# A change to a kernel

A Trainium2 kernel in raw Bass. Each change is traced through the code before it is run; then its result is given, and at the end why.

## The inputs

The reference program's inputs, by name, type and shape:

~~~text
x: float32 [4, 1024, 1024]
ctx_1024: float32 [4, 1024, 512]
L0_xattn_Wq: float32 [128, 512]
L0_xattn_bq: float32 [128]
L0_xattn_Wk: float32 [128, 512]
L0_xattn_bk: float32 [128]
L0_ffn_gate_w: float32 [32, 1024]
L0_ffn_gate_b: float32 [32]
L0_ffn_w_gate: float32 [32, 1024, 512]
L0_ffn_b_gate: float32 [32, 512]
L0_ffn_w_up: float32 [32, 1024, 512]
L0_ffn_b_up: float32 [32, 512]
L0_ffn_w_down: float32 [32, 512, 1024]
L0_ffn_b_down: float32 [32, 1024]
~~~

## The kernel

This version passes the check below. Parts that the changes do not touch are left out, as marked.

~~~python
from contextlib import ExitStack
import concourse.bass as bass
from concourse import mybir
ALU = mybir.AluOpType
ACT = mybir.ActivationFunctionType
AX_X = mybir.AxisListType.X
F32 = mybir.dt.float32
F16 = mybir.dt.float16
I32 = mybir.dt.int32
U32 = mybir.dt.uint32
P = 128
EPS = 1e-5
# ... lines 13 to 15 left out
LO, HI = 0, 1
PASSES = ((HI, HI), (HI, LO), (LO, HI))
S_ROWS = 256.0
# ... lines 19 to 25 left out
    def __init__(self, sem, base=0):
        self.sem, self.base, self.n = sem, base, 0
# ... lines 28 to 32 left out
def alone(eng, sem, value, passed):
    eng.wait_ge(sem, value)
    eng.sem_inc(passed, 1)
def guarded(eng, cond, body):
    if cond is None or cond is True:
        body()
    elif cond is not False:
        with eng.If(cond):
            body()
def at(nc, value, most):
    if isinstance(value, int):
        return bass.ds(value, 1)
    return bass.ds(nc.s_assert_within(value, 0, most, skip_runtime_bounds_check_because="guarded by the loops"), 1)
def xattn_moe_kernel(nc, x, ctx_in, Wq, bq, Wk, bk, gate_w, gate_b, w_gate, b_gate, w_up, b_up,
                     w_down, b_down, acc):
    B, L, H = x.shape
    C = ctx_in.shape[2]
    D = Wq.shape[0]
    E, _, I = w_gate.shape
    T = B * L
    NT = L // P
    KH, KC, KI = H // P, C // P, I // P
    HALF = 512
    assert L == H == 1024 and D == P and acc.shape[0] == T + P
    SLOTS = E * T
    NCHUNK = 3 * KH * I // CHUNK
    MAXT = 256
# ... lines 60 to 62 left out
    xn_tab = nc.dram_tensor("xn_tab", (T + P, 2 * H), F16, kind="Internal").ap()
    xn_rows = xn_tab.rearrange("(n p) h -> n p h", p=P)
    slots = nc.dram_tensor("slots", (SLOTS + 2 * P, 4), I32, kind="Internal").ap()
    with ExitStack() as whole:
# ... lines 67 to 69 left out
        W = whole.enter_context(nc.sbuf_tensor("W", [P, 2, 2, NCHUNK * CHUNK], F16))
        stage = whole.enter_context(nc.sbuf_tensor("stage", [P, RING, CHUNK], F32))
# ... lines 72 to 74 left out
        idxg = whole.enter_context(nc.sbuf_tensor("idxg", [P, 4], I32))
        xg = whole.enter_context(nc.sbuf_tensor("xg", [P, 2 * H], F16))
        s_idxg = whole.enter_context(nc.semaphore("gather_idx_in"))
        s_xg = whole.enter_context(nc.semaphore("rows_gathered"))
# ... lines 79 to 86 left out
        def cut_hi(act, e, par, c):
            act.wait_ge(s_stage[c % RING], 32 * e + 16 * (c // RING) + 16)
            act.activation(W[:, par, HI, c * CHUNK:(c + 1) * CHUNK], stage[:, c % RING, :], ACT.Copy, scale=S_W).then_inc(s_whi, 1)
        def cut_lo(dve, e, par, c):
            dve.wait_ge(s_whi, NCHUNK * e + c + 1)
            dve.scalar_tensor_tensor(out=W[:, par, LO, c * CHUNK:(c + 1) * CHUNK], in0=stage[:, c % RING, :], scalar=S_W,
                                     in1=W[:, par, HI, c * CHUNK:(c + 1) * CHUNK], op0=ALU.mult, op1=ALU.subtract).then_inc(s_wlo, 1)
        attention_and_routing(nc, locals())
        experts(nc, locals())
def attention_and_routing(nc, g):
    B, L, H, C, D, E, T = g["B"], g["L"], g["H"], g["C"], g["D"], g["E"], g["T"]
    NT, KH, KC, HALF, SLOTS, MAXT = g["NT"], g["KH"], g["KC"], g["HALF"], g["SLOTS"], g["MAXT"]
    x_rows, acc_rows, xn_rows, slots = g["x_rows"], g["acc_rows"], g["xn_rows"], g["slots"]
    ident, tile_start, slot_row = g["ident"], g["tile_start"], g["slot_row"]
    ctx_in, acc, xn_tab = g["ctx_in"], g["acc"], g["xn_tab"]
    W, stage, NCHUNK, s_wlo = g["W"], g["stage"], g["NCHUNK"], g["s_wlo"]
    with ExitStack() as ctx:
        def sb(name, shape, dt):
            return ctx.enter_context(nc.sbuf_tensor(name, shape, dt))
        def psum(name, shape, dt):
            return ctx.enter_context(nc.psum_tensor(name, shape, dt))
# ... lines 108 to 116 stand in the diff
        before = sb("before", [P, P], F32)
        upto = sb("upto", [E, E], F32)
        ones = sb("ones", [P, P], F32)
        WT = sb("WT", [P, 2, KC, D], F32)
        gateT = sb("gateT", [P, KH, E], F32)
        bqk = sb("bqk", [P, 2], F32)
        gb = sb("gb", [P, E], F32)
# ... lines 124 to 136 left out
        sc = sb("sc", [P, 2], F32)
# ... lines 138 to 159 left out
        assert B % 2 == 0 and L * KC == NT * C == NCHUNK * CHUNK - KH * L and CHUNK == 2 * H == 2 * L
        W_flat = W[:, :, :, :].rearrange("p a b c -> p a (b c)")
        AT = W_flat[:, :, 0:2 * KH * L].rearrange("p a (c k l) -> p a c k l", c=2, k=KH)
        cxT = W_flat[:, 0, 2 * KH * L:].bitcast(F32).rearrange("p (c l) -> p c l", c=KC)
        cx = W_flat[:, 1, 2 * KH * L:].bitcast(F32).rearrange("p (t c) -> p t c", t=NT)
        x1 = stage[:, 0, :].rearrange("p (t h) -> p t h", t=2)
        qk = stage[:, 1, :].rearrange("p (w l) -> p w l", w=2)
        prob = stage[:, 2, 0:L]
        xs = stage[:, 2, L:]
# ... lines 169 to 183 stand in the diff
        s_ctx = sem("ctx_in")
        s_past = sem("waits_passed")
        s_small = sem("small_in")
        s_const = sem("consts")
        s_padfill = sem("pad_filled")
        s_padout = sem("pad_stored")
        s_ready = sem("dve_consts")
# ... lines 191 to 195 left out
        s_cT = sem("ctx_transposed")
        s_cTev = sem("ctxT_evacuated")
        s_qk = sem("qk_done")
        s_qkev = sem("qk_evacuated")
        s_E = sem("energy_done")
        s_nmx = sem("negmax_ready")
        s_exp = sem("exp_done")
# ... lines 203 to 217 stand in the diff
        s_hi2 = sem("ln2_hi")
        s_lo2 = sem("ln2_lo")
        s_x2T = sem("ln2_transposed")
        s_x2Tev = sem("ln2T_evacuated")
        s_lgt = sem("logits_done")
        s_lgev = sem("logits_read")
        s_nv0 = sem("top1_ready")
# ... lines 225 to 237 left out
        CTX_STEPS = range(2, 2 + NT // 2)
        def batch(bk):
            return bk[0] + bk[1]
        def following(bk):
            return bk[0], bk[1] + 1
        def per(n, bk, offset):
# ... lines 244 to 249 stand in the diff
            if bk is None:
                return None
            if s >= lag:
                return (bk, s - lag) if s - lag < NT else None
            return None if first(bk) else ((bk[0], bk[1] - 1), NT + s - lag)
        def par(bk):
            b = batch(bk)
            return slice(b % 2, b % 2 + 1) if isinstance(b, int) else at(nc, b % 2, 1)
        def schedule(eng, step, prepare):
# ... lines 259 to 263 left out
            for b in range(B - 1):
                more = b < B - 2
                for s in range(2, NT):
                    step(s, (b, 1), (b, 0), more)
                for s in range(2):
                    step(s, (b, 2), (b, 1), more)
            for s in range(2, NT + 2):
                step(s, None, (B - 1, 0), None)
        def beside_product(s, b1, b2, more):
            return b1 is not None and b2 is not None and lagged(b2, s, 1) is not None and more is not False
        def product_of(s, b1):
            return psE if b1 is None and s % 2 else psM
        @block.sync
        def _(sp):
            for t in range(2):
                sp.sem_inc(s_xnout[t], 16)
            def load_x(dst, sems, b, t):
                sp.dma_start(dst[:, t % 2, :], x_rows[at(nc, b, B - 1), t].rearrange("o p h -> (o p) h")).then_inc(sems[t % 2], 16)
            def load_ctx(b):
                sp.dma_start(cx[:], ctx_in[at(nc, b, B - 1)].rearrange("o (t p) c -> p (o t) c", p=P)).then_inc(s_ctx, 16)
# ... lines 284 to 287 left out
            sp.dma_start(bqk[:, 1:2], g["bk"].rearrange("(d o) -> d o", o=1)).then_inc(s_small, 16)
# ... lines 289 to 300 left out
            sp.dma_start(xn_rows[T // P], zero.bitcast(F16)).then_inc(s_padout, 16)
# ... lines 302 to 307 left out
            def step(s, b1, b2, more):
                if b1 is None and s == 2:
                    for done in (s_xs, s_alo, s_xlo, s_E):
                        sp.wait_ge(done, B * NT)
                    for c in range(RING):
                        g["load_chunk"](sp, 0, c)
                def next_x1():
                    alone(sp, s_xs, tile(b1, s + 1), s_past)
                    if s < NT - 2:
                        load_x(x1, s_x1, batch(b1), s + 2)
                    else:
                        load_x(x1, s_x1, batch(following(b1)), s + 2 - NT)
# ... lines 320 to 327 stand in the diff
                    n = tile(b2, s)
                    sp.wait_ge(s_x2, tile(b2, s + 1))
                    sp.dma_start(acc_rows[bass.ds(n, 1)].rearrange("o p h -> (o p) h"), xr[:, s % 2, :]).then_inc(s_x2out[s % 2], 16)
                    sp.wait_ge(s_lo2, tile(b2, s + 1))
                    sp.dma_start(xn_rows[bass.ds(n, 1)].rearrange("o p h -> (o p) h"),
                                 x2h[:, s % 2].rearrange("p h a -> p (h a)")).then_inc(s_xnout[s % 2], 16)
                    if s < NT - 2 or b1 is not None:
                        alone(sp, s_x2out[s % 2], per(8 * NT, b2, 16 * (s // 2 + 1)), s_past)
                        load_x(xr, s_xr, batch(b2 if s < NT - 2 else following(b2)), (s + 2) % NT)
# ... lines 337 to 340 left out
            for t in range(2):
                sp.wait_ge(s_xnout[t], 16 * (B * NT // 2 + 1))
            for t in range(2):
                sp.wait_ge(s_slotout[t], 16 * TOPK * (B * NT // 2))
            sp.dma_start(g["idxg"][:], slots[0:P, :]).then_inc(g["s_idxg"], 16)
            for t in range(2):
                sp.wait_ge(s_x2out[t], 16 * B * NT // 2)
        @block.gpsimd
        def _(pool):
# ... lines 350 to 375 left out
            def step(s, b1, b2, more):
                if b2 is not None and first(b2) and s == 1:
                    pool.wait_ge(s_padout, 16 * 5)
                if b1 is not None:
                    guarded(pool, more if s < 2 else None, lambda: inverse_root(0, tile(b1, s + 1)))
                done = lagged(b2, s, 2)
                if done:
                    bt, n = done
                    alone(pool, s_pack, tile(bt, n + 1), s_past)
# ... lines 385 to 392 left out
            pool.indirect_dma_start(out=g["xg"][:], out_offset=None, in_=xn_tab[:, :],
                                    in_offset=bass.IndirectOffsetOnAxis(g["idxg"][:, 0:1].bitcast(U32), 0)).then_inc(g["s_xg"], 16)
        @block.scalar
        def _(act):
            for n in range(2 * KC + KH):
                act.wait_ge(s_wT, n + 1)
                if n < 2 * KC:
                    act.activation(WT[:, n // KC, n % KC, :], psT[:, n % 2 * HALF:n % 2 * HALF + D], ACT.Copy).then_inc(s_wTev, 1)
                else:
                    act.activation(gateT[:, n - 2 * KC, :], psT[:, n % 2 * HALF:n % 2 * HALF + E], ACT.Copy).then_inc(s_wTev, 1)
            def context(bk, pair):
                act.wait_ge(s_cT, per(NT // 2, bk, pair + 1))
                act.activation(cxT[:, :, pair * 2 * P:(pair + 1) * 2 * P].rearrange("p c (t q) -> p t c q", t=2),
                               psT[:, :].rearrange("p (t c q) -> p t c q", t=2, c=KC), ACT.Copy).then_inc(s_cTev, 1)
            def prepare():
                for pair in range(NT // 2):
                    context((0, 0), pair)
                act.wait_ge(s_padout, 16 * 5)
            def step(s, b1, b2, more):
                own = more if s < 2 else None
                late = lagged(b2, s, 1)
# ... lines 414 to 436 stand in the diff
                    act.activation(x2h[:, n % 2, :, HI], xs2[:], ACT.Copy, scale=S_ROWS).then_inc(s_hi2, 1)
                    act.wait_ge(s_x2T, tile(bt, n + 1))
                    act.activation(x2T[:], psT[:, :].rearrange("p (k q) -> p k q", q=P), ACT.Copy).then_inc(s_x2Tev, 1)
                    hi_parts()
                    if s in CTX_STEPS:
                        guarded(act, more, lambda: context(following(b1), s - CTX_STEPS[0]))
# ... lines 443 to 462 stand in the diff
                    act.wait_ge(s_xs2, tile(bt, n + 1))
# ... lines 464 to 480 stand in the diff
                                   accum_out=es[:, n % 2:n % 2 + 1]).then_inc(s_ex, 1)
                if b1 is None and 3 <= s < NT:
                    if s == 3:
                        act.wait_ge(s_xm, (B - 1) * NT)
                        act.wait_ge(s_qk, 4 * B)
                    g["cut_hi"](act, 0, 0, s - 3)
# ... lines 487 to 490 left out
        def _(pe):
            pe.wait_ge(s_const, 8)
            pe.wait_ge(s_small, 16 * 6)
            for n in range(2 * KC + KH):
                if n >= 2:
                    pe.wait_ge(s_wTev, n - 1)
                dst = psT[:, n % 2 * HALF:]
                if n < 2 * KC:
                    pe.transpose(dst[:, 0:D], wqk_in[:, n // KC, n % KC * P:(n % KC + 1) * P], ident[:]).then_inc(s_wT, 1)
                else:
                    k = n - 2 * KC
                    pe.transpose(dst[:, 0:E], gate_in[:, k * P:(k + 1) * P], ident[0:E, 0:E]).then_inc(s_wT, 1)
            pe.wait_ge(s_wTev, 2 * KC + KH)
            pe.wait_ge(s_ready, 1)
            def energies(m):
                for h in range(2):
                    op = pe.matmul(psE[:, h * HALF:(h + 1) * HALF], qk[:, 0, m * P:(m + 1) * P],
                                   qk[:, 1, h * HALF:(h + 1) * HALF], start=True, stop=True)
                op.then_inc(s_E, 1)
            def transpose_block(src, done, k):
                op = pe.transpose(psT[:, k * P:(k + 1) * P], src[:, k * P:(k + 1) * P], ident[:])
                if k == KH - 1:
                    op.then_inc(done, 1)
            def transpose_words(src, done):
                for k in range(KH):
                    transpose_block(src, done, k)
            def logits_block(k):
                op = pe.matmul(psR[:, 0:E], x2T[:, k, :], gateT[:, k, :], start=k == 0, stop=k == KH - 1)
                if k == KH - 1:
                    op.then_inc(s_lgt, 1)
            def context(bk, pair):
                if pair == 0:
                    alone(pe, s_ctx, per(16, bk, 16), s_past)
                for t in range(2):
                    for c in range(KC):
                        op = pe.transpose(psT[:, t * HALF + c * P:t * HALF + (c + 1) * P],
                                          cx[:, 2 * pair + t, c * P:(c + 1) * P], ident[:])
                op.then_inc(s_cT, 1)
# ... lines 529 to 538 stand in the diff
                    op.then_inc(s_qk, 1)
                pe.wait_ge(s_qkev, per(4, bk, 4))
                energies(0)
            def prepare():
                for pair in range(NT // 2):
                    if pair:
                        pe.wait_ge(s_cTev, pair)
                    context((0, 0), pair)
                queries_and_keys((0, 0))
            def product(out, bk, t, h, blocks, beside=None):
                for k in blocks:
# ... lines 550 to 568 stand in the diff
                def logits_beside(m):
                    if m == 2:
                        pe.wait_ge(s_x2Tev, tile(bt, n + 1))
                        if n >= 1 or not first(bt):
# ... lines 573 to 604 stand in the diff
                        alone(pe, s_x2, tile(b2, NT), s_past)
                        queries_and_keys(following(b1))
                    guarded(pe, more, next_batch)
                rank(bt, n)
            def rank(bt, n):
                pe.wait_ge(s_mask, tile(bt, n + 1))
                pe.wait_ge(s_seen, tile(bt, n + 1))
                pe.matmul(psQ[:, 0:E], before[:], mask[:, n % 2, :], start=True, stop=False)
                pe.matmul(psQ[:, 0:E], ones[:], seen[:], start=False, stop=True).then_inc(s_rank, 1)
            def step(s, b1, b2, more):
                if beside_product(s, b1, b2, more):
                    both(s, b1, b2, more)
                    return
                own = more if s < 2 else None
                late = lagged(b2, s, 1)
                def next_energies():
                    if s < NT - 1:
                        pe.wait_ge(s_exp, tile(b1, s + 1))
# ... lines 623 to 653 stand in the diff
                    product(product_of(s, b1), b2, s, 1, range(KH // 2))
                if late:
                    pe.wait_ge(s_x2Tev, tile(bt, n + 1))
                    if n >= 1 or not first(bt):
                        pe.wait_ge(s_lgev, tile(bt, n))
# ... lines 659 to 679 stand in the diff
                            if b2 is not None:
                                alone(pe, s_x2, tile(b2, NT), s_past)
                            queries_and_keys(following(b1))
                        guarded(pe, more, next_batch)
                if late:
                    rank(bt, n)
            schedule(pe, step, prepare)
            pe.wait_ge(s_seen, B * NT + 1)
# ... lines 688 to 692 left out
            pe.matmul(psM[0:1, 0:MAXT], ones[0:E, 0:1], ge[:], start=True, stop=True).then_inc(s_tail, 1)
        @block.vector
        def _(dve):
# ... lines 696 to 698 left out
            def layernorm(which, out, src, ready, n):
                v = Tally(s_ln[which], n * 3)
                for h in range(2):
                    v.inc(dve.bn_stats(st[:, h, :], src[:, h * HALF:(h + 1) * HALF]))
                alone(dve, v.sem, v.now(), s_past)
# ... lines 704 to 706 left out
                dve.tensor_scalar(out, src, mv[:, 0:1], rstd[:, which:which + 1], ALU.subtract, ALU.mult).then_inc(ready, 1)
            first = Tally(s_once)
            dve.wait_ge(s_const, 11)
            link(first, dve.tensor_copy(iota_e[:], iota_i[:]))
            link(first, dve.tensor_scalar(ebase[:], iota_e[:], float(T), None, ALU.mult))
            link(first, dve.tensor_copy(iota_t[:], iota_ti[:]))
            link(first, dve.tensor_copy(tok[:], tok_i[:]))
# ... lines 714 to 716 left out
            dve.wait_ge(s_wTev, 2 * KC + KH)
            def queries_and_keys(bk):
                for n in range(4):
                    dve.wait_ge(s_qk, per(4, bk, n + 1))
                    dve.tensor_scalar(qk[:, n // 2, n % 2 * HALF:(n % 2 + 1) * HALF], quarter[n],
                                      bqk[:, n // 2:n // 2 + 1], None, ALU.add).then_inc(s_qkev, 1)
            def step(s, b1, b2, more):
                own = more if s < 2 else None
                def maximum_and_norm():
# ... lines 726 to 728 left out
                    dve.tensor_scalar(nmx[:, 0:1], mx[:, 0:1], -1.0, None, ALU.mult).then_inc(s_nmx, 1)
                    dve.wait_ge(s_x1[s % 2], per(8 * NT, b1, 16 * (s // 2 + 1)))
                    layernorm(0, xs[:], x1[:, s % 2, :], s_xs, tile(b1, s))
                    dve.wait_ge(s_exp, tile(b1, s + 1))
                    link(v, dve.reciprocal(sc[:, 1:2], psm[:, 0:1]))
                    dve.tensor_scalar(sc[:, 0:1], sc[:, 1:2], S_PROB, None, ALU.mult).then_inc(s_sc, 1)
                    assert v.n == 2
# ... lines 736 to 745 stand in the diff
                late, latest = lagged(b2, s, 1), lagged(b2, s, 2)
                if late:
                    bt, n = late
                    dve.wait_ge(s_hi2, tile(bt, n + 1))
                    dve.scalar_tensor_tensor(out=x2h[:, n % 2, :, LO], in0=xs2[:], scalar=S_ROWS, in1=x2h[:, n % 2, :, HI],
                                             op0=ALU.mult, op1=ALU.subtract).then_inc(s_lo2, 1)
                if latest:
# ... lines 753 to 757 left out
                    for k in range(TOPK):
                        v.inc(dve.tensor_tensor_reduce(out=junk[:, k, :], in0=oh[:, j, k, :], in1=rk[:], scale=1.0, scalar=0.0,
                                                       op0=ALU.mult, op1=ALU.add, accum_out=dest_f[:, k:k + 1]))
                    alone(dve, v.sem, v.now(), s_past)
                    if n >= 2 or batch(bt) > 0:
                        dve.wait_ge(s_slotout[j], per(8 * NT * TOPK, bt, 16 * TOPK * (n // 2)))
# ... lines 764 to 766 left out
                    link(v, dve.tensor_scalar(wt[:], ex[:, j, :], er[:], None, ALU.mult))
                    v.inc(dve.tensor_copy(pack[:, j, :, 1].bitcast(F32), wt[:]))
                    v.inc(dve.tensor_scalar(pack[:, j, :, 2].bitcast(F32), wt[:], 1.0 / (S_ACT * S_W), None, ALU.mult))
# ... lines 770 to 773 left out
                    alone(dve, s_pack, tile(bt, n + 1), s_past)
                    assert v.n == 11
                if b1 is not None:
                    guarded(dve, own, lo_parts)
                if late:
# ... lines 779 to 783 left out
                    alone(dve, s_lgev, tile(bt, n + 1), s_past)
                    link(v, dve.max(v8[:, j, :], lg[:]))
                    dve.tensor_scalar(nv0[:, j:j + 1], v8[:, j, 0:1], -1.0, None, ALU.mult).then_inc(s_nv0, 1)
# ... lines 787 to 793 left out
                if b2 is not None and s < NT:
                    dve.wait_ge(s_xr[s % 2], per(8 * NT, b2, 16 * (s // 2 + 1)))
                    dve.wait_ge(s_xm, tile(b2, s + 1))
                    dve.scalar_tensor_tensor(out=xr[:, s % 2, :], in0=product_of(s, b1)[:], scalar=1.0 / (S_ROWS * S_PROB),
                                             in1=xr[:, s % 2, :], op0=ALU.mult, op1=ALU.add).then_inc(s_x2, 1)
                    alone(dve, s_x2, tile(b2, s + 1), s_past)
                    if late:
                        alone(dve, s_x2T, tile(b2, s), s_past)
# ... lines 802 to 804 left out
                if b1 is not None and s == NT - 1:
                    guarded(dve, more, lambda: queries_and_keys(following(b1)))
            schedule(dve, step, lambda: queries_and_keys((0, 0)))
            z = Tally(s_once, first.n)
            dve.wait_ge(s_tail, 1)
            link(z, dve.tensor_copy(ncol[:, 3:4], psQ[0:E, 0:1]))
            link(z, dve.tensor_scalar(ge[:, 0:T // P], iota_t[:, 0:T // P], float(P), ncol[:, 3:4], ALU.mult, ALU.is_lt))
# ... lines 812 to 814 left out
            link(z, dve.tensor_scalar(ncol[:, 1:2], ncol[:, 0:1], -float(P), float(T), ALU.mult, ALU.add))
            dve.wait_ge(s_tail, 2)
            link(z, dve.tensor_copy(ncol[:, 2:3], psR[0:E, 0:1]))
            link(z, dve.tensor_scalar(ge[:], iota_t[:], ncol[:, 2:3], ncol[:, 1:2], ALU.is_ge, ALU.mult))
# ... lines 819 to 824 left out
            link(z, dve.scalar_tensor_tensor(out=rowf[:], in0=iota_t[0:1, :], scalar=float(P), in1=psM[0:1, 0:MAXT],
                                             op0=ALU.mult, op1=ALU.add))
# ... lines 827 to 830 left out
def experts(nc, g):
    H, E, I, T = g["H"], g["E"], g["I"], g["T"]
    KH, KI, HALF, NCHUNK, MAXT = g["KH"], g["KI"], g["HALF"], g["NCHUNK"], g["MAXT"]
# ... lines 834 to 842 left out
    with ExitStack() as ctx:
        def sb(name, shape, dt):
            return ctx.enter_context(nc.sbuf_tensor(name, shape, dt))
        def psum(name, shape, dt):
            return ctx.enter_context(nc.psum_tensor(name, shape, dt))
        def sem(name):
            return ctx.enter_context(nc.semaphore(name))
        bias = sb("bias", [P, 2, 2 * I + H], F32)
        idxg, xg, s_idxg, s_xg = g["idxg"], g["xg"], g["s_idxg"], g["s_xg"]
        idxs = sb("idxs", [P, 4], I32)
        idxs_last = sb("idxs_last", [P, 4], I32)
        xT = sb("xT", [P, KH, P, 2], F16)
# ... lines 855 to 858 left out
        ahl = sb("ahl", [P, I, 2], F16)
        aT = sb("aT", [P, KI, P, 2], F16)
        y = sb("y", [P, H], F32)
        y_last = sb("y_last", [P, H], F32)
        xg_w = xg[:, :].bitcast(F32)
        ahl_w = ahl[:, :, :].rearrange("p i a -> p (i a)").bitcast(F32)
        psG = psum("psG", [P, HALF], F32)
        psU = psum("psU", [P, HALF], F32)
        psX = psum("psX", [P, KH * P], F32)
        psA = psum("psA", [P, KI * P], F32)
        psY = psum("psY", [P, 2 * HALF], F32)
        s_past = sem("waits_passed")
# ... lines 871 to 887 left out
        s_ahi = sem("act_hi")
        s_alo = sem("act_lo")
        s_xTev = sem("xT_evacuated")
# ... lines 891 to 898 left out
        def load_bias(act, e, par):
            for lo, hi, src in ((0, I, g["b_gate"]), (I, 2 * I, g["b_up"]), (2 * I, 2 * I + H, g["b_down"])):
                act.dma_start(bias[:, par, lo:hi], src[at(nc, e, E - 1), :].to_broadcast([P, hi - lo])).then_inc(s_bias, 16)
        def load_slots(sp, dst, i, done):
            row = sp.value_load(slot_row[0:1, at(nc, i, MAXT - 1)], min_val=0, max_val=slots.shape[0] - P)
            sp.dma_start(dst[:], slots[bass.ds(row, P), :]).then_inc(done, 16)
        @block.sync
        def _(sp):
            sp.wait_ge(s_xg, 16)
            load_slots(sp, idxg, 1, s_idxg)
            def step(i, prev_guard):
                alone(sp, s_xg, 16 * i + 32, s_past)
                load_slots(sp, idxg, i + 2, s_idxg)
                def prev():
                    alone(sp, s_added, i, s_past)
                    load_slots(sp, idxs, i - 1, s_idxs)
                guarded(sp, prev_guard, prev)
# ... lines 916 to 926 left out
            alone(sp, s_idxg, 16 * tt + 32, s_past)
        @block.gpsimd
        def _(pool):
            def gather(i):
                alone(pool, s_idxg, 16 * i + 16, s_past)
                pool.indirect_dma_start(out=xg[:], out_offset=None, in_=xn_tab[:, :],
                                        in_offset=bass.IndirectOffsetOnAxis(idxg[:, 0:1].bitcast(U32), 0)).then_inc(s_xg, 16)
            def scatter(i):
                alone(pool, s_y, i + 1, s_past)
# ... lines 936 to 955 left out
            alone(pool, s_y, tt, s_past)
            pool.indirect_dma_start(out=acc[:, :], out_offset=bass.IndirectOffsetOnAxis(idxs_last[:, 0:1].bitcast(U32), 0),
                                    in_=y_last[:], in_offset=None, compute_op=ALU.add).then_inc(s_scat, 16)
            alone(pool, s_xg, 16 * tt + 32, s_past)
            alone(pool, s_scat, 16 * tt, s_past)
        @block.scalar
        def _(act):
            def evac_x(i):
                act.wait_ge(s_X, i + 1)
                act.activation(xT[:].rearrange("p k q a -> p (k q a)").bitcast(F32), psX[:], ACT.Copy).then_inc(s_xTev, 1)
            def evac_a(i):
                act.wait_ge(s_A, i + 1)
                act.activation(aT[:].rearrange("p k q a -> p (k q a)").bitcast(F32), psA[:], ACT.Copy).then_inc(s_aTev, 1)
            def weigh_y(i):
# ... lines 970 to 972 left out
                act.activation(y[:], psY[:], ACT.Copy, scale=idxs[:, 2:3].bitcast(F32)).then_inc(s_y0, 1)
# ... lines 974 to 976 left out
            def step(i, e, par, t0, j, more, later, prev_guard):
                def loads():
                    if j == MIN_TILES - 1:
                        alone(act, s_y, t0 + 1, s_past)
                        load_bias(act, e + 1, 1 - par)
                    for c in LOAD[j]:
                        def load(c=c):
                            alone(act, s_wlo, NCHUNK * e + NCHUNK + c - RING + 1, s_past)
# ... lines 985 to 987 left out
                        else:
                            guarded(act, later, load)
                def free_gate_up():
                    alone(act, s_U, t0, s_past)
                def cut_one(n):
                    c = CUT[j][n]
                    if c == 0:
                        guarded(act, prev_guard, free_gate_up)
# ... lines 996 to 998 left out
                if j is not None:
                    guarded(act, more, lambda: cut_one(0))
                act.wait_ge(s_gmin, i + 1)
                act.activation(sg[:], gt[:], ACT.Sigmoid, scale=ALPHA).then_inc(s_sig, 1)
                guarded(act, prev_guard, lambda: evac_a(i - 1))
                if j is not None:
                    guarded(act, more, lambda: cut_one(1))
                evac_x(i + 1)
                act.wait_ge(s_act, i + 1)
                act.activation(ahl[:, :, HI], av[:], ACT.Copy, scale=S_ACT).then_inc(s_ahi, 1)
                guarded(act, prev_guard, lambda: weigh_y(i - 1))
                if j is not None:
                    guarded(act, more, loads)
# ... lines 1012 to 1025 left out
            act.activation(y_last[:], psY[:], ACT.Copy, scale=idxs_last[:, 2:3].bitcast(F32)).then_inc(s_y0, 1)
        @block.vector
        def _(dve):
            def finish_y(i, par):
                dve.wait_ge(s_y0, i + 2)
                dve.scalar_tensor_tensor(out=y[:], in0=bias[:, par, 2 * I:], scalar=idxs[:, 1:2].bitcast(F32), in1=y[:],
                                         op0=ALU.mult, op1=ALU.add).then_inc(s_y, 1)
            def step(i, e, par, j, more, prev_guard):
# ... lines 1034 to 1036 left out
                dve.scalar_tensor_tensor(out=gt[:], in0=psG[:], scalar=1.0 / (S_ROWS * S_W), in1=bias[:, par, 0:I],
                                         op0=ALU.mult, op1=ALU.add).then_inc(s_gread, 1)
                dve.wait_ge(s_gread, i + 1)
                dve.tensor_scalar(gt[:], gt[:], LIMIT, None, ALU.min).then_inc(s_gmin, 1)
                if j is not None:
                    guarded(dve, more, lambda: cut_lo(dve, e + 1, 1 - par, CUT[j][0]))
                dve.wait_ge(s_sig, i + 1)
                dve.tensor_tensor(gt[:], gt[:], sg[:], ALU.mult).then_inc(s_glu, 1)
                dve.wait_ge(s_U, i + 1)
                dve.scalar_tensor_tensor(out=up[:], in0=psU[:], scalar=1.0 / (S_ROWS * S_W), in1=bias[:, par, I:2 * I],
                                         op0=ALU.mult, op1=ALU.add).then_inc(s_uread, 1)
# ... lines 1048 to 1051 left out
                dve.scalar_tensor_tensor(out=av[:], in0=up[:], scalar=1.0, in1=gt[:], op0=ALU.add, op1=ALU.mult).then_inc(s_act, 1)
                if j is not None:
                    guarded(dve, more, lambda: cut_lo(dve, e + 1, 1 - par, CUT[j][1]))
                dve.wait_ge(s_ahi, i + 1)
                dve.scalar_tensor_tensor(out=ahl[:, :, LO], in0=av[:], scalar=S_ACT, in1=ahl[:, :, HI],
                                         op0=ALU.mult, op1=ALU.subtract).then_inc(s_alo, 1)
                guarded(dve, prev_guard, lambda: finish_y(i - 1, 1 - par if j == 0 else par))
# ... lines 1059 to 1069 left out
            dve.scalar_tensor_tensor(out=y_last[:], in0=bias[:, 1, 2 * I:], scalar=idxs_last[:, 1:2].bitcast(F32), in1=y_last[:],
                                     op0=ALU.mult, op1=ALU.add).then_inc(s_y, 1)
        @block.tensor
        def _(pe):
            def weights(par, part, first, n):
                return W[:, par, part, first:first + n]
            def rows_times(ps, par, offset, done):
                for k in range(KH):
                    for n, (a, c) in enumerate(PASSES):
                        op = pe.matmul(ps[:], xT[:, k, :, a], weights(par, c, offset + k * I, I),
                                       start=k == 0 and n == 0, stop=k == KH - 1 and n == 2)
                op.then_inc(done, 1)
            def transpose_rows():
                for n in range(KH):
                    op = pe.transpose(psX[:, n * P:(n + 1) * P], xg_w[:, n * P:(n + 1) * P], ident[:])
                op.then_inc(s_X, 1)
            def transpose_act(i):
                pe.wait_ge(s_ahi, i + 1)
                pe.wait_ge(s_alo, i + 1)
# ... lines 1089 to 1091 left out
            def down(i, par):
                pe.wait_ge(s_aTev, i + 1)
                pe.wait_ge(s_y0, i + 1)
                for h in range(2):
                    for k in range(KI):
                        for n, (a, c) in enumerate(PASSES):
                            op = pe.matmul(psY[:, h * HALF:(h + 1) * HALF], aT[:, k, :, a],
                                           weights(par, c, 2 * KH * I + k * H + h * HALF, HALF),
                                           start=k == 0 and n == 0, stop=k == KI - 1 and n == 2)
                op.then_inc(s_Y, 1)
            def step(i, e, par, first, prev_guard):
                def weights_cut(chunks):
                    if first:
                        alone(pe, s_wlo, NCHUNK * e + chunks, s_past)
                pe.wait_ge(s_xTev, i + 1)
                weights_cut(PER_W)
                guarded(pe, prev_guard, lambda: pe.wait_ge(s_gread, i))
# ... lines 1109 to 1149 left out
~~~

## The check

Each version is built for the chip and then run in the instruction-level simulator with its race detector on. The run must end, and the outputs must be finite and agree with the reference within bounds. A version can fail by a data race, a semaphore race, a deadlock, NaN or inf, wrong values, a read of memory that it has not written, or a refusal by the build. The simulator fills memory that was never written with NaN and refuses most reads of bytes that still belong to an earlier tile.

## Change 1, to the kernel above

~~~diff
--- before.py
+++ after.py
@@ -108,9 +108,9 @@
         def sem(name):
             return ctx.enter_context(nc.semaphore(name))
         xr = sb("xr", [P, 2, H], F32)
-        XT = sb("XT", [P, KH, L, 2], F16)
-        xnh = sb("xnh", [P, H, 2], F16)
-        ah = sb("ah", [P, 2, L, 2], F16)
+        XT = sb("XT", [P, 2, KH, L], F16)
+        xnh = [sb("xnh", [P, 2, H], F16)[:, :, :], g["xg"][:, :].rearrange("p (a h) -> p a h", a=2)]
+        ah = sb("ah", [P, 2, 2, L], F16)
         xs2 = sb("xs2", [P, H], F32)
         x2h = sb("x2h", [P, 2, H, 2], F16)
         x2T = sb("x2T", [P, KH, P], F32)
@@ -169,15 +169,11 @@
         padding = ah[:, :, :, :].rearrange("p a b c -> p (a b c)").bitcast(I32).rearrange("p (r c) -> p r c", c=4)
         wqk_in = xs[:, :].rearrange("p (w c) -> p w c", w=2)
         gate_in = prob[0:E, :]
-        xnh_w = xnh[:, :, :].rearrange("p h a -> p (h a)").bitcast(F32)
-        ah_w = [ah[:, j, :, :].rearrange("p h a -> p (h a)").bitcast(F32) for j in range(2)]
-        XT_w = XT[:, :, :, :].rearrange("p k l a -> p (k l a)").bitcast(F32).rearrange("p (k l) -> p k l", k=KH)
         psE = psum("psE", [P, 2 * HALF], F32)
         psM = psum("psM", [P, 2 * HALF], F32)
         psT = psum("psT", [P, 2 * HALF], F32)
         psQ = psum("psQ", [P, HALF], F32)
         psR = psum("psR", [P, HALF], F32)
-        psT_pairs = psT[:, :].bitcast(F16).rearrange("p (k q a) -> p a k q", k=KH, a=2)
         quarter = [psM[:, 0:HALF], psM[:, HALF:], psE[:, 0:HALF], psE[:, HALF:]]
         s_x1 = [sem(f"x1_in{t}") for t in range(2)]
         s_xr = [sem(f"xr_in{t}") for t in range(2)]
@@ -203,15 +199,13 @@
         s_sc = sem("prob_scale_ready")
         s_ahi = sem("prob_hi")
         s_alo = sem("prob_lo")
-        s_AT = sem("prob_transposed")
-        s_ATev = sem("probT_evacuated")
+        s_AT = [sem(f"probT_in{t}") for t in range(2)]
         s_var = [sem(f"variance{n}_ready") for n in (1, 2)]
         s_rstd = [sem(f"rstd{n}_ready") for n in (1, 2)]
         s_xs = sem("ln1_ready")
         s_xhi = sem("ln1_hi")
         s_xlo = sem("ln1_lo")
-        s_xT = sem("ln1_transposed")
-        s_xTev = sem("ln1T_evacuated")
+        s_xT = [sem(f"ln1T_in{t}") for t in range(2)]
         s_xm = sem("xm_done")
         s_x2 = sem("x2_ready")
         s_xs2 = sem("ln2_ready")
@@ -244,6 +238,8 @@
             return bk[0] * n + (bk[1] * n + offset)
         def tile(bk, offset):
             return per(NT, bk, offset)
+        def landed(bk, n):
+            return per(8 * NT, bk, 16 * n)
         def first(bk):
             return isinstance(bk[0], int) and batch(bk) == 0
         def lagged(bk, s, lag):
@@ -320,8 +316,18 @@
                 def next_ctx():
                     alone(sp, s_cT, per(NT // 2, b1, NT), s_past)
                     load_ctx(batch(b1) + 2)
+                def transposes():
+                    sp.wait_ge(s_alo, tile(b1, s + 1))
+                    sp.dma_start_transpose(out=AT[:, par(b1), :, :, s * P:(s + 1) * P].rearrange("p o a k q -> p (o a k) q"),
+                                           in_=ah[:, s % 2].rearrange("p a l -> p (a l)")).then_inc(s_AT[s % 2], 16)
+                    sp.wait_ge(s_xlo, tile(b1, s + 1))
+                    if b2 is not None:
+                        sp.wait_ge(s_xm, tile(b2, s + 1))
+                    sp.dma_start_transpose(out=XT[:, :, :, s * P:(s + 1) * P].rearrange("p a k q -> p (a k) q"),
+                                           in_=xnh[s % 2].rearrange("p a h -> p (a h)")).then_inc(s_xT[s % 2], 16)
                 if b1 is not None:
                     guarded(sp, more if s < 2 or s >= NT - 2 else None, next_x1)
+                    guarded(sp, more if s < 2 else None, transposes)
                     if s == NT - 2:
                         guarded(sp, None if first(b1) else b1[0] < B - 3, next_ctx)
                 if b2 is not None and s < NT:
@@ -414,23 +420,16 @@
                 def exponent():
                     act.wait_ge(s_nmx, tile(b1, s + 1))
                     act.activation(prob[:], psE[:], ACT.Exp, bias=nmx[:, 0:1], accum_out=psm[:, 0:1]).then_inc(s_exp, 1)
-                def attention_out(bk, m):
-                    act.wait_ge(s_AT, tile(bk, m + 1))
-                    dst = AT[:, par(bk), :, :, m * P:(m + 1) * P].rearrange("p o a k q -> p (o a) k q")
-                    act.activation(dst, psT_pairs, ACT.Copy).then_inc(s_ATev, 1)
                 def hi_parts():
+                    if s >= 2 or not first(b1):
+                        act.wait_ge(s_AT[s % 2], landed(b1, s // 2))
+                        act.wait_ge(s_xT[s % 2], landed(b1, s // 2))
                     act.wait_ge(s_sc, tile(b1, s + 1))
-                    act.activation(ah[:, s % 2, :, HI], prob[:], ACT.Copy, scale=sc[:, 0:1]).then_inc(s_ahi, 1)
+                    act.activation(ah[:, s % 2, HI, :], prob[:], ACT.Copy, scale=sc[:, 0:1]).then_inc(s_ahi, 1)
                     act.wait_ge(s_xs, tile(b1, s + 1))
-                    act.activation(xnh[:, :, HI], xs[:], ACT.Copy, scale=S_ROWS).then_inc(s_xhi, 1)
-                def rows_out(s):
-                    act.wait_ge(s_xT, tile(b1, s + 1))
-                    act.activation(XT_w[:, :, s * P:(s + 1) * P], psT[:, :].rearrange("p (k q) -> p k q", q=P),
-                                   ACT.Copy).then_inc(s_xTev, 1)
+                    act.activation(xnh[s % 2][:, HI, :], xs[:], ACT.Copy, scale=S_ROWS).then_inc(s_xhi, 1)
                 if beside_product(s, b1, b2, more):
                     bt, n = late
-                    if s == 0:
-                        attention_out(b2, NT - 1)
                     exponent()
                     act.wait_ge(s_xnout[n % 2], per(8 * NT, bt, 16 * (n // 2 + 1)))
                     act.wait_ge(s_xs2, tile(bt, n + 1))
@@ -443,20 +442,11 @@
                     act.wait_ge(s_nv0, tile(bt, n + 1))
                     act.activation(ex[:, n % 2, :], v8[:, n % 2, 0:TOPK], ACT.Exp, bias=nv0[:, n % 2:n % 2 + 1],
                                    accum_out=es[:, n % 2:n % 2 + 1]).then_inc(s_ex, 1)
-                    if s > 0:
-                        attention_out(b1, s - 1)
-                    rows_out(s)
                     return
                 if b1 is not None:
                     guarded(act, own, exponent)
-                    if s >= 1 and b2 is not None:
-                        guarded(act, own, lambda: attention_out(b1, s - 1))
-                    elif s >= 1:
-                        if s - 1 in CTX_STEPS:
-                            context(following(b1), s - 1 - CTX_STEPS[0])
-                        rows_out(s - 1)
-                if b2 is not None and s == 0:
-                    attention_out(b2, NT - 1)
+                    if b2 is None and s - 1 in CTX_STEPS:
+                        context(following(b1), s - 1 - CTX_STEPS[0])
                 if late:
                     bt, n = late
                     act.wait_ge(s_xnout[n % 2], per(8 * NT, bt, 16 * (n // 2 + 1)))
@@ -464,17 +454,12 @@
                     act.activation(x2h[:, n % 2, :, HI], xs2[:], ACT.Copy, scale=S_ROWS).then_inc(s_hi2, 1)
                 if b1 is not None:
                     guarded(act, own, hi_parts)
-                    if s >= 1 and b2 is None:
-                        attention_out(b1, s - 1)
                 if late:
                     act.wait_ge(s_x2T, tile(bt, n + 1))
                     act.activation(x2T[:], psT[:, :].rearrange("p (k q) -> p k q", q=P), ACT.Copy).then_inc(s_x2Tev, 1)
                 if b1 is not None and b2 is not None:
                     if s in CTX_STEPS:
                         guarded(act, more, lambda: context(following(b1), s - CTX_STEPS[0]))
-                    guarded(act, own, lambda: rows_out(s))
-                elif b1 is not None and s == NT - 1:
-                    rows_out(s)
                 if late:
                     act.wait_ge(s_nv0, tile(bt, n + 1))
                     act.activation(ex[:, n % 2, :], v8[:, n % 2, 0:TOPK], ACT.Exp, bias=nv0[:, n % 2:n % 2 + 1],
@@ -529,10 +514,6 @@
             def queries_and_keys(bk):
                 pe.wait_ge(s_cTev, per(NT // 2, bk, NT // 2))
                 for n in range(4):
-                    if n == 1 and not first(bk):
-                        pe.wait_ge(s_xTev, NT * batch(bk))
-                        pe.wait_ge(s_alo, NT * batch(bk))
-                        transpose_words(ah_w[(NT - 1) % 2], s_AT)
                     for c in range(KC):
                         op = pe.matmul(quarter[n], WT[:, n // 2, c, :], cxT[:, c, n % 2 * HALF:(n % 2 + 1) * HALF],
                                        start=c == 0, stop=c == KC - 1)
@@ -550,19 +531,23 @@
                     for n, (a, c) in enumerate(PASSES):
                         if beside is not None:
                             beside(3 * (k - blocks[0]) + n)
-                        op = pe.matmul(out[:, h * HALF:(h + 1) * HALF], XT[:, k, t * P:(t + 1) * P, a],
+                        op = pe.matmul(out[:, h * HALF:(h + 1) * HALF], XT[:, a, k, t * P:(t + 1) * P],
                                        AT[:, par(bk), c, k, h * HALF:(h + 1) * HALF].rearrange("p o q -> p (o q)"),
                                        start=k == 0 and n == 0, stop=k == KH - 1 and n == 2)
                 return op
+            def inputs_landed(bk, s, h):
+                if s == 0:
+                    for t in range(2):
+                        pe.wait_ge(s_AT[t], landed(bk, NT // 4 * (h + 1)))
+                if h == 0:
+                    pe.wait_ge(s_xT[s % 2], landed(bk, s // 2 + 1))
             def both(s, b1, b2, more):
                 bt, n = lagged(b2, s, 1)
                 held = range(10, 10 + KH)
                 def x2_beside(m):
                     if m == held[0]:
-                        if s == 0:
-                            pe.wait_ge(s_ATev, tile(b2, NT))
-                        else:
-                            pe.wait_ge(s_xTev, tile(b1, s))
+                        if s - 1 in CTX_STEPS and more:
+                            pe.wait_ge(s_cTev, per(NT // 2, following(b1), s - CTX_STEPS[0]))
                         pe.wait_ge(s_xs2, tile(bt, n + 1))
                     if m in held:
                         transpose_block(xs2, s_x2T, m - held[0])
@@ -573,32 +558,17 @@
                             pe.wait_ge(s_lgev, tile(bt, n))
                     if 2 <= m < 2 + KH:
                         logits_block(m - 2)
-                def probs_beside(m):
-                    if s == 0:
-                        return
-                    if m == 4:
-                        if s in CTX_STEPS:
-                            guarded(pe, more, lambda: alone(pe, s_cTev, per(NT // 2, following(b1), s - CTX_STEPS[0] + 1), s_past))
-                        pe.wait_ge(s_alo, tile(b1, s))
-                    if m >= 4:
-                        transpose_block(ah_w[(s - 1) % 2], s_AT, m - 4)
                 pe.wait_ge(s_x2, tile(b2, s))
-                if s == 0:
-                    pe.wait_ge(s_ATev, tile(b2, NT))
+                inputs_landed(b2, s, 0)
                 product(psM, b2, s, 0, range(KH), x2_beside)
+                inputs_landed(b2, s, 1)
                 product(psM, b2, s, 1, range(KH // 2), logits_beside)
                 if s in CTX_STEPS:
                     guarded(pe, more, lambda: context(following(b1), s - CTX_STEPS[0]))
-                product(psM, b2, s, 1, range(KH // 2, KH), probs_beside).then_inc(s_xm, 1)
+                product(psM, b2, s, 1, range(KH // 2, KH)).then_inc(s_xm, 1)
                 if s < NT - 1:
                     pe.wait_ge(s_exp, tile(b1, s + 1))
                     energies(s + 1)
-                if s > 0:
-                    pe.wait_ge(s_ATev, tile(b1, s))
-                else:
-                    pe.wait_ge(s_x2Tev, tile(bt, n + 1))
-                pe.wait_ge(s_xlo, tile(b1, s + 1))
-                transpose_words(xnh_w, s_xT)
                 if s == NT - 1:
                     def next_batch():
                         alone(pe, s_exp, tile(b1, NT), s_past)
@@ -623,31 +593,17 @@
                         energies(s + 1)
                 if b1 is not None and b2 is None:
                     next_energies()
-                if b1 is not None and s >= 1:
-                    def attention_in():
-                        alone(pe, s_xTev, tile(b1, s), s_past)
-                        pe.wait_ge(s_alo, tile(b1, s))
-                        transpose_words(ah_w[(s - 1) % 2], s_AT)
-                    guarded(pe, own, attention_in)
-                if b2 is not None and s == 0 and batch(b2) == B - 1:
-                    alone(pe, s_xTev, tile(b2, NT), s_past)
-                    pe.wait_ge(s_alo, tile(b2, NT))
-                    transpose_words(ah_w[(NT - 1) % 2], s_AT)
                 if b2 is not None and s < NT:
                     if b1 is None and s > 2:
                         pe.wait_ge(s_exp, B * NT)
                         pe.wait_ge(s_x2, tile(b2, s - 1))
                     elif s > 0 or not first(b2):
                         pe.wait_ge(s_x2, tile(b2, s))
-                    if s == 0:
-                        pe.wait_ge(s_ATev, tile(b2, NT - 1))
+                    inputs_landed(b2, s, 0)
                     product(product_of(s, b1), b2, s, 0, range(KH))
-                if b2 is not None and s == 0:
-                    alone(pe, s_ATev, tile(b2, NT), s_past)
+                    inputs_landed(b2, s, 1)
                 if late:
                     bt, n = late
-                    if b1 is not None and s >= 1:
-                        guarded(pe, own, lambda: alone(pe, s_ATev, tile(b1, s), s_past))
                     pe.wait_ge(s_xs2, tile(bt, n + 1))
                     transpose_words(xs2, s_x2T)
                 if b2 is not None and s < NT:
@@ -659,21 +615,15 @@
                     for k in range(KH):
                         logits_block(k)
                 if b1 is not None:
-                    if b2 is None and s >= 1:
-                        pe.wait_ge(s_ATev, tile(b1, s))
                     if s in CTX_STEPS:
+                        if s - 1 in CTX_STEPS:
+                            pe.wait_ge(s_cTev, per(NT // 2, following(b1), s - CTX_STEPS[0]))
                         guarded(pe, more, lambda: context(following(b1), s - CTX_STEPS[0]))
                 if b2 is not None and s < NT:
                     product(product_of(s, b1), b2, s, 1, range(KH // 2, KH)).then_inc(s_xm, 1)
                 if b1 is not None:
-                    if s in CTX_STEPS:
-                        guarded(pe, more, lambda: alone(pe, s_cTev, per(NT // 2, following(b1), s - CTX_STEPS[0] + 1), s_past))
-                    def rows_in():
-                        pe.wait_ge(s_xlo, tile(b1, s + 1))
-                        transpose_words(xnh_w, s_xT)
-                        if b2 is not None:
-                            next_energies()
-                    guarded(pe, own, rows_in)
+                    if b2 is not None:
+                        guarded(pe, own, next_energies)
                     if s == NT - 1:
                         def next_batch():
                             alone(pe, s_exp, tile(b1, NT), s_past)
@@ -736,10 +686,10 @@
                 def lo_parts():
                     dve.wait_ge(s_ahi, tile(b1, s + 1))
                     dve.wait_ge(s_sc, tile(b1, s + 1))
-                    dve.scalar_tensor_tensor(out=ah[:, s % 2, :, LO], in0=prob[:], scalar=sc[:, 0:1],
-                                             in1=ah[:, s % 2, :, HI], op0=ALU.mult, op1=ALU.subtract).then_inc(s_alo, 1)
+                    dve.scalar_tensor_tensor(out=ah[:, s % 2, LO, :], in0=prob[:], scalar=sc[:, 0:1],
+                                             in1=ah[:, s % 2, HI, :], op0=ALU.mult, op1=ALU.subtract).then_inc(s_alo, 1)
                     dve.wait_ge(s_xhi, tile(b1, s + 1))
-                    dve.scalar_tensor_tensor(out=xnh[:, :, LO], in0=xs[:], scalar=S_ROWS, in1=xnh[:, :, HI],
+                    dve.scalar_tensor_tensor(out=xnh[s % 2][:, LO, :], in0=xs[:], scalar=S_ROWS, in1=xnh[s % 2][:, HI, :],
                                              op0=ALU.mult, op1=ALU.subtract).then_inc(s_xlo, 1)
                 if b1 is not None:
                     guarded(dve, own, maximum_and_norm)
~~~

### Trace

1. Hunks in order.
- Tensors: `XT` becomes [P,2,KH,L]. `xnh` becomes two buffers, the second a view of `xg`. `ah` becomes [P,2,2,L].
- Views: `xnh_w`, `ah_w`, `XT_w` and `psT_pairs` go.
- Semaphores: `s_AT`, `s_ATev`, `s_xT`, `s_xTev` become `s_AT[2]`, `s_xT[2]`. `landed` is added.
- SP: `transposes()` issues two DMA transposes per step.
- ScalarE: both psT evacuations go, and `hi_parts` gains two waits.
- TensorE: transposes of `ah` and `xnh` go, and `inputs_landed` and `s_cTev` waits come in.
- VectorE: `lo_parts` writes the planar layout.

2. Shapes and space. `XT` is 2·8·1024·2 = 32 KiB before and after, `ah` is 8 KiB both times, and the new `xnh` is 4 KiB as before. `xg` is [P, 2048] F16, so its (a=2, h=1024) view fits. There are four semaphores before and four after. `padding` still flattens four dims of `ah` to the same bytes.

3. Does the transpose put elements where the product reads them? Input `ah[:, s % 2]` is [128, 2048] with column a·1024 + k·128 + p. The output is [128, 16, 128]. In `AT` the a stride is KH·L and the k stride is L, so (o a k) merges into 16 blocks of step 1024. Block j = 8a+k receives columns 128j..128j+127, and element q becomes source row q. That gives `AT[p, par, a, k, s*128+q]`. `XT` has the same strides, and `product` reads `XT[:, a, k, ...]`, consistent with it. Dtype is 2 bytes, 128 partitions, destination SBUF, offsets s·256 bytes (32-byte aligned), issued from SP: the Trainium skill's DMA page allows exactly this. It also warns that two transposing streams corrupt each other. Every printed transpose is on SP, so there is one stream.

4. Counts. `landed(bk, n)` is 64·batch + 16n, with four transposes of each parity per batch, 64 in all. In batch 0, step 2, ScalarE waits `s_AT[0]` >= 16 and `s_xT[0]` >= 16, which is the step 0 transfer. Step 7 waits 48 on parity 1, covering steps 1, 3, 5. Batch 1, step 0 waits 64, all of batch 0. Can two transfers on one semaphore overlap, the hazard the DMA page describes? SP issues step s only after `s_alo` for s, VectorE needs `s_ahi` first, and ScalarE increments that only after the s−2 transfer counted fully. The `s_xT` chain through `s_xhi`, `s_xlo` is alike. No partial count can be mistaken.

5. Reuse of `ah` and `xnh`. ScalarE's HI write follows those waits, and VectorE's LO write follows `s_ahi` or `s_xhi`, so both sit behind the old DMA read. The first writes for s = 0, 1 have no transfer to await. The `padding` bytes in `ah` are protected by ScalarE's `s_padout` >= 80 in `prepare`.

6. Readiness of product inputs. At s = 0, half 0 waits for two transfers of each parity: tiles 0–3, columns 0–511. Half 1 waits for four of each: tiles 4–7. Later steps rely on TensorE having passed those. Each step waits `s_xT[s % 2]` >= 64b + 16(s//2+1): s=0 gives 16, s=3 gives 32, s=7 gives 64. Both the `both` path and the generic path place these before the matmuls.

7. Overwriting `XT` and `AT`. The `XT` column block s of batch b1 is issued after `s_xm` >= tile(b2, s+1), whose product s was the only reader of that block. `AT` for batch 2, step 0 overwrites parity 0, read by all eight products of batch 0. SP already waited `s_xm` >= 8 at step 7 with b1 = 1, b2 = 0. That wait stands earlier on SP's own queue, so it holds.

8. psT after the removed waits. After the set-up transposes, users are now `xs2` transposes and `context`. In `both`, step 3: context pair 0 was written at step 2, and the new `s_cTev` wait is 4·following + 1, needed before `transpose_block` at m = 10. Step 6 waits for +4, after pair 3. Context itself follows `s_x2Tev` taken at m = 2 of `logits_beside`. In the first batch, s = 3, 4, 5 wait for pairs 1, 2, 3 evacuated. Pair 3 is covered by `queries_and_keys`. Step 2 follows `prepare`, whose queries waited for all four. The generic path lacks such a wait before `transpose_words(xs2)`. Can a context precede it? With both batches live and late rows, that path is taken only when `more` is False, and then `guarded` emits no context. That closes it.

9. Other removed waits. `queries_and_keys` lost `s_xTev` and `s_alo`. They ordered only the psT transpose removed with them. Energies still wait `s_exp`, and psM reuse still waits `s_x2`.

10. Deadlock. SP step s waits `s_alo`, `s_xlo`, `s_xm(b2,s)`, then `s_x2` and `s_lo2(b2,s)`. The last comes from VectorE at step s+1, after ScalarE's hi2. That ScalarE step first needs exponent s+1, whose energies TensorE issued at step s, and VectorE's step s+1 needs an x1 tile SP loaded at s−1. Neither needs a later SP instruction. ScalarE's hi_parts at s+1 needs transfers of s−1, already issued. At the batch turn, TensorE step 0, half 1 needs the `AT` tile 7 transfer, issued on SP step 7 before its `s_lo2` wait. In the first batch, context evacuation precedes hi_parts on ScalarE, and TensorE's `s_cTev` wait comes after energies s+1. There is no cycle.

11. The alias `xg`. The final gather writes `xg` while `xnh[1]` could still be read. The last read is s = 7 of batch B−1. TensorE waits `s_xT[1]` >= 64B before that product, then `s_xm`, `s_x2`, `s_lo2`, `s_xnout` and SP's final waits lead to the `idxg` load. Pool's wait on it is among left-out lines, but the gather reads that loaded index.

12. Early weights. `cut_hi` writes W parity 0 after `s_xm` >= (B−1)·NT. TensorE's `s_AT` waits put all parity 0 transfers behind that count. Stage loads touch neither `ah` nor `xnh`.

13. Forecast. No fault appears in the printed lines. The riskiest access is the DMA write of `XT` beside the previous batch's product, closed by `sp.wait_ge(s_xm, tile(b2, s + 1))`. What remains is the builder's acceptance of the 3-D transposed output. A pass is expected.

Verdict before the run: it passes the check (chance of passing: 82 in 100).

### Result

The version deadlocked.

~~~text
DeadlockException: Deadlock detected!
simulate(): machine quiescent with 42 timeline(s) still parked — deadlock:
  core 0 I-1589: parked on SemWait { wait: SyncWait { sync_type: semaphore, id: 131, ant_name: Some("negmax_ready"), wait_mode: sem_ge_imm, wait_value: Some(29), wait_reg: None }, receive_overhead_ns: 8 }
  core 0 I-3505: parked on SemWait { wait: SyncWait { sync_type: semaphore, id: 127, ant_name: Some("ctxT_evacuated"), wait_mode: sem_ge_imm, wait_value: Some(17), wait_reg: None }, receive_overhead_ns: 29 }
~~~

## Trying a fix

`ctxT_evacuated` is `s_cTev`; only TensorE's added waits can ask for 17. `negmax_ready` 29 is ScalarE's `exponent` at batch 3, step 4 (24 + 5). At step 3 of batch 3, `per(NT // 2, following(b1), s - CTX_STEPS[0])` is 4·4 + 1 = 17. With B = 4, inferred from these numbers, batch 4 does not exist: `more` is False and the generic path runs. There `guarded` drops the context on TensorE and ScalarE, so `s_cTev` ends at 16, but the added wait before it is unguarded. TensorE stops before `next_energies`, so energies 4 and the 29th maximum never come. The wait must share the context's guard. Testing plain truth could drop it in the first batch, whose `more` is set on left-out lines. The wait in `both` already tests `more`.

~~~diff
--- before.py
+++ after.py
@@ -618,5 +618,5 @@
                     if s in CTX_STEPS:
                         if s - 1 in CTX_STEPS:
-                            pe.wait_ge(s_cTev, per(NT // 2, following(b1), s - CTX_STEPS[0]))
+                            guarded(pe, more, lambda: pe.wait_ge(s_cTev, per(NT // 2, following(b1), s - CTX_STEPS[0])))
                         guarded(pe, more, lambda: context(following(b1), s - CTX_STEPS[0]))
                 if b2 is not None and s < NT:
~~~

The wait now exists exactly where the context that it protects for exists. The first batch keeps its waits for 5, 6 and 7; the last batch has none and needs none, because `queries_and_keys` waited for all 16 evacuations before its energies. No count or space changes. The remaining risk is a fault later in the last batch or in the hand-over to the experts, which the deadlocked run never reached, such as the reuse of `xg`. A pass is likely. Chance of passing: 86 in 100.

The patched version passed the check.

The pass confirms that the unguarded wait was the only fault this check met, and that the hand-over to the experts and the reuse of `xg` hold in it; the patched version was not run on a chip. The patch cures the fault: wait and context now share one condition. It adds no order and gives up no part of the change. No other printed place needs the same edit.

## Why change 1 failed

The rule comes from the code: a wait may run only where the increments that reach its count are issued too. Before the change the waits for a context's evacuation stood under that context's own condition, in `guarded(pe, more, lambda: alone(pe, s_cTev, ...))`, so wait and context vanished together.

A chip would hang as well (not run): the Trainium skill's page on debugging hangs lists unsatisfiable semaphore waits as a cause.

The trace in hindsight. Step 8 went wrong. Its sentence "The generic path lacks such a wait before `transpose_words(xs2)`" is true, since the wait stands after that transpose, and so is "`guarded` emits no context". The conclusion "That closes it" holds for the safety of psT alone: the step never asked whether the new wait was dropped along with the context. Evaluating that wait at b = B - 2, s = 3 gives 4B + 1 against a final total of 4B. In `both` the same wait carries `and more`, and the removed waits were wrapped in `guarded(pe, more, ...)`; either contrast pointed to it. Step 8 also misnumbered the pairs: counted from 0, as in its "pair 0", the first batch's waits at s = 3, 4, 5 cover pairs 0, 1, 2. That slip did not cause the hang.

Step 10's "There is no cycle" followed steady batches, the batch turn and the first batch, but not the last one. No cycle was needed, since one wait had no increment. Step 13's "No fault appears in the printed lines" was false, because the faulty wait is printed in the diff. Its riskiest access, the DMA write of `XT`, was not where the fault lay.

To carry over. When a wait is moved out of a conditional wrapper, evaluate its value in each iteration where its producer is switched off, here those of the last batch, and compare it with the semaphore's final total.
